# A change to a kernel

A Trainium2 kernel in raw Bass. Each change is traced through the code before it is run; then its result is given, and at the end why.

## The inputs

From the reference program:

~~~python
kernel_name = 'mk_xattn_ffn_d4_seqx_r4_4601e8'
~~~

The reference program's inputs, by name, type and shape:

~~~text
x: float32 [8, 512, 256]
ctx_1024: float32 [8, 512, 256]
mask_BxS2_if0: int32 [8, 512]
mask_Bx1x1xS2_bf1: bool [8, 1, 1, 512]
L0_xattn_Wk: float32 [256, 256]
L0_xattn_bk: float32 [256]
L0_xattn_Wv: float32 [256, 256]
L0_xattn_bv: float32 [256]
L0_xattn_Wq: float32 [256, 256]
L0_xattn_bq: float32 [256]
L0_xattn_Woff: float32 [80, 256]
L0_xattn_boff: float32 [80]
L0_xattn_Wo: float32 [256, 256]
L0_xattn_bo: float32 [256]
L0_ffn_router_w: float32 [256, 14]
L0_ffn_w1: float32 [14, 256, 512]
L0_ffn_b1: float32 [14, 512]
L0_ffn_w2: float32 [14, 512, 256]
L0_ffn_b2: float32 [14, 256]
L1_xattn_Wq: float32 [256, 256]
L1_xattn_bq: float32 [256]
L1_xattn_Wk: float32 [256, 256]
L1_xattn_bk: float32 [256]
L1_xattn_Wv: float32 [256, 256]
L1_xattn_bv: float32 [256]
L1_xattn_Wo: float32 [256, 256]
L1_xattn_bo: float32 [256]
L1_ffn_w1: float32 [1024, 256]
L1_ffn_b1: float32 [1024]
L1_ffn_w2: float32 [256, 1024]
L1_ffn_b2: float32 [256]
L2_xattn_W_Q: float32 [256, 1024]
L2_xattn_W_K: float32 [256, 1024]
L2_xattn_W_V: float32 [256, 1024]
L2_xattn_W_O: float32 [1024, 256]
L2_ffn_W_r: float32 [256, 256]
L2_ffn_W_k: float32 [256, 256]
L2_ffn_W_v: float32 [256, 256]
L2_ffn_mu_r: float32 [256]
L2_ffn_mu_k: float32 [256]
L3_xattn_Wq: float32 [256, 256]
L3_xattn_bq: float32 [256]
L3_xattn_Wk: float32 [256, 256]
L3_xattn_bk: float32 [256]
L3_xattn_Wv: float32 [256, 256]
L3_xattn_bv: float32 [256]
L3_xattn_Wo: float32 [256, 256]
L3_xattn_bo: float32 [256]
L3_ffn_g1: float32 [256]
L3_ffn_w_qkv: float32 [256, 768]
L3_ffn_w_o: float32 [256, 256]
L3_ffn_g2: float32 [256]
L3_ffn_w_router: float32 [256, 8]
L3_ffn_w1: float32 [8, 256, 512]
L3_ffn_w2: float32 [8, 512, 256]
~~~

## The kernel

This version passes the check below. Parts that the changes do not touch are left out, as marked.

~~~python
from contextlib import ExitStack
import concourse.bass as bass
from concourse import mybir
F32 = mybir.dt.float32
BF16 = mybir.dt.bfloat16
I32 = mybir.dt.int32
U32 = mybir.dt.uint32
ACT = mybir.ActivationFunctionType
ALU = mybir.AluOpType
AX_X = mybir.AxisListType.X
P = 128
B, S, D = 8, 512, 256
QT = S // P
TILES = B * QT
DK = D // P
H = 16
SLOT = 32
LN_EPS = 1e-5
RMS_EPS = 1e-6
NEG = -1e30
# ... lines 21 to 26 left out
        self.nc, self.ctx, self.dram = nc, ctx, dram
        self.n = 0
        def sb(name, shape, dt=F32):
            return ctx.enter_context(nc.sbuf_tensor(name, shape, dt))
        self.x = sb("x_res", [P, TILES, D])
        self.nT = sb("normed_T", [P, DK, B * S])
        self.ctxT = sb("ctx_T", [P, DK, B * S])
        self.ident = sb("ident", [P, P])
        self.ones = sb("ones", [P, P])
        self.eps = sb("eps", [P, 2])
        self.stage_sems = []
    def sem(self, name):
        self.n += 1
        self.stage_sems.append(self.nc.alloc_semaphore(name=f"{name}_{self.n}"))
        return self.stage_sems[-1]
    def end_stage(self):
        self.nc.clear_and_free_semaphores(self.stage_sems)
        self.nc.all_engine_barrier()
        self.stage_sems = []
def batch_cols(b):
    return bass.ds(b * S, S)
# ... lines 48 to 51 left out
        def _(sp):
            sp.dma_start(C.x[:], C.dram["x"].rearrange("b (t p) d -> p (b t) d", p=P)).then_inc(loaded, 16)
            sp.dma_start(C.ctxT[:], C.dram["ctx_T"].rearrange("(k p) t -> p k t", p=P)).then_inc(loaded, 16)
            sp.wait_ge(loaded, 32)
        @block.gpsimd
        def _(pool):
            nc.gpsimd.memset(C.ones[:], 1.0).then_inc(memset_done, 1)
            nc.gpsimd.memset(C.eps[:, 0:1], LN_EPS).then_inc(made, 1)
            nc.gpsimd.memset(C.eps[:, 1:2], RMS_EPS).then_inc(made, 1)
            pool.wait_ge(memset_done, 1)
            nc.gpsimd.affine_select(out=C.ident[:], in_=C.ones[:], compare_op=ALU.is_equal, fill=0.0, base=0,
                                    pattern=[[-1, P]], channel_multiplier=1).then_inc(made, 1)
    C.end_stage()
def norm_stage(nc, C, keep=None, gain=None, layer=True, src=None):
    src = C.x if src is None else src
    uid = C.n
    with ExitStack() as ctx:
        def sb(name, shape, dt=F32):
            return ctx.enter_context(nc.sbuf_tensor(f"{name}_{uid}", shape, dt))
# ... lines 71 to 77 left out
        turned = [ctx.enter_context(nc.psum_tensor(f"turned{i}_{uid}", [P, S], F32)) for i in range(2 * DK)]
# ... lines 79 to 84 left out
                def _(sp):
                    sp.dma_start(gain_row[:], gain.partition_broadcast(P)).then_inc(gain_loaded, 16)
# ... lines 87 to 136 left out
            def _(pe):
                with pe.Fori(0, B // 2) as pair:
                    for u in range(2):
                        b = pair * 2 + u
                        pe.wait_ge(normed_ready, b + 1)
                        pe.wait_ge(copied, pair * 2)
                        for k in range(DK):
                            for t in range(QT):
                                ins = nc.tensor.transpose(turned[2 * u + k][:, t * P:(t + 1) * P],
                                                          normed[:, u, t, k * P:(k + 1) * P], C.ident[:])
                        ins.then_inc(turned_ready, 1)
# ... lines 148 to 166 left out
        def _(sp):
            sp.dma_start(C.dram["out"].rearrange("b (t p) d -> p (b t) d", p=P), C.x[:]).then_inc(stored, 16)
            sp.wait_ge(stored, 16)
def attention_stage(nc, C, w, hd, cross=True, causal=False, rope=False, biased=False, masked=False, res=None):
    res = C.x if res is None else res
    uid = C.n
# ... lines 173 to 175 left out
    U = HG * QT
    VC = HG * hd
    KO = H * hd // P
    scale = float(hd) ** -0.5
    kvT = C.ctxT if cross else C.nT
    with ExitStack() as ctx:
        def sb(name, shape, dt=F32):
            return ctx.enter_context(nc.sbuf_tensor(f"{name}_{uid}", shape, dt))
        def psum(name, n):
            return [ctx.enter_context(nc.psum_tensor(f"{name}{i}_{uid}", [P, 512], F32)) for i in range(n)]
# ... lines 186 to 189 left out
        wo = sb("w_o", [P, KO, D])
# ... lines 191 to 193 left out
        kv_chunk = sb("kv_chunk", [P, DK, S])
        probs = [sb(f"probs{i}", [P, S]) for i in range(3)]
        probsT = [sb(f"probsT{i}", [P, S]) for i in range(2)]
        neg_max = sb("neg_max", [P, 4])
        sums = [sb(f"sums{u}", [P, U]) for u in range(2)]
        recip = sb("recip", [P, U])
        heads = sb("heads_out", [P, QT, H * hd])
        headsT = sb("heads_out_T", [P, KO, S])
        added = sb("added", [P, D])
        if rope:
            cos, sin = sb("cos", [P, S]), sb("sin", [P, S])
            turn_a, turn_b = sb("turn_a", [P, S]), sb("turn_b", [P, S])
        if biased:
            bq, bk = sb("b_q", [P, G]), sb("b_k", [P, G])
            bv, bo = sb("b_v", [P, H * hd]), sb("b_o", [P, D])
        if masked:
            mask_in = sb("mask_in", [1, B * S], mybir.dt.uint8)
            mask = sb("mask_bias", [1, B * S])
            mask_slot = sb("mask_slot", [1, P])
        if causal:
            future = sb("future", [P, P])
        ps_proj, ps_s, ps_t, ps_o = psum("ps_proj", 2), psum("ps_scores", 2), psum("ps_turned", 2), psum("ps_out", 2)
        weights, prepared = C.sem("weights"), C.sem("prepared")
        kv_staged, w_staged, projected = C.sem("kv_staged"), C.sem("w_staged"), C.sem("projected")
        q_ready, v_ready = C.sem("q_ready"), C.sem("v_ready")
        scored, maxed, exp_done = C.sem("scored"), C.sem("maxed"), C.sem("exp_done")
        turned, copied, summed = C.sem("turned"), C.sem("copied"), C.sem("summed")
        normalised, headsT_turned, headsT_copied = C.sem("normalised"), C.sem("headsT_turned"), C.sem("headsT_copied")
        out_ready, out_taken = C.sem("out_ready"), C.sem("out_taken")
        loads = [(w_all[m], w[m].rearrange("(c p) n -> p c n", p=P)) for m in names]
# ... lines 224 to 233 left out
        def keys(t):
            return (t + 1) * P if causal else S
# ... lines 236 to 239 left out
            def _(sp):
                for to, of in loads:
                    sp.dma_start(to[:], of).then_inc(weights, 16)
            @block.gpsimd
            def _(pool):
                pool.wait_ge(weights, 16 * len(loads))
                with pool.Fori(0, B) as b:
                    pool.wait_ge(projected, b * G)
                    nc.gpsimd.tensor_copy(kv_chunk[:], kvT[:, :, batch_cols(b)]).then_inc(kv_staged, 1)
                    with pool.Fori(0, G // 2) as pair:
                        for u in range(2):
                            g = pair * 2 + u
                            pool.wait_ge(projected, b * G + pair * 2)
                            for m in names:
                                nc.gpsimd.tensor_copy(w_g[m][u][:], w_all[m][:, :, bass.ds(g * P, P)]) \
                                    .then_inc(w_staged, 1)
# ... lines 256 to 427 left out
def stage_tensors(nc, ctx, uid):
    def sb(name, shape, dt=F32):
        return ctx.enter_context(nc.sbuf_tensor(f"{name}_{uid}", shape, dt))
    def psum(name, n, dt=F32):
        return [ctx.enter_context(nc.psum_tensor(f"{name}{i}_{uid}", [P, 2048 // mybir.dt.size(dt)], dt)) for i in range(n)]
    return sb, psum
def channel_mix_stage(nc, C, w):
    with ExitStack() as ctx:
        sb, psum = stage_tensors(nc, ctx, C.n)
        wr, wk, wv = (sb(n, [P, DK, D]) for n in ("w_r", "w_k", "w_v"))
        mu, rest = sb("mu", [P, 2, DK]), sb("one_less_mu", [P, 2, DK])
# ... lines 439 to 442 left out
        ps_k, ps_o = psum("ps_k", 2 * DK), psum("ps_rv", QT)
        weights, mixed_ready, k_ready = C.sem("weights"), C.sem("mixed_ready"), C.sem("k_ready")
        k_acted, out_ready, gate_ready, out_taken = C.sem("k_acted"), C.sem("out_ready"), C.sem("gate_ready"), C.sem("out_taken")
        with nc.Block() as block:
            @block.sync
            def _(sp):
                for to, of in ((wr, w["r"]), (wk, w["k"]), (wv, w["v"])):
                    sp.dma_start(to[:], of.rearrange("(c p) n -> p c n", p=P)).then_inc(weights, 16)
                sp.dma_start(mu[:], w["mu"]).then_inc(weights, 16)
# ... lines 452 to 509 left out
            def _(act):
                with act.Fori(0, B // 2) as pair:
                    for u in range(2):
                        b = pair * 2 + u
                        for t in range(QT):
                            act.wait_ge(out_ready, b * QT + t + 1)
                            if t >= 2:
                                act.wait_ge(out_taken, b * QT + t - 1)
                            else:
                                act.wait_ge(out_taken, b * QT)
                            nc.scalar.activation(gate[:, t % 2, :], ps_o[t][:, :D], ACT.Sigmoid).then_inc(gate_ready, 1)
    C.end_stage()
def router_stage(nc, C, w, experts, share, capacity=None, add=None):
    E, N = experts, TILES * experts
    BITS = 30
    with ExitStack() as ctx:
        sb, psum = stage_tensors(nc, ctx, C.n)
# ... lines 527 to 539 left out
            before, zeros = sb("before", [P, E, TILES]), sb("zeros", [P, TILES])
            lower = sb("lower", [P, P])
        ps_l, ps_t, ps_c, ps_e = psum("ps_logits", 2), psum("ps_turned", 2), psum("ps_counts", 1), psum("ps_equal", 2)
        weights, logitsT_ready, logitsT_copied = C.sem("weights"), C.sem("logitsT_ready"), C.sem("logitsT_copied")
        turned, taken, less_max, exp_ready = C.sem("turned"), C.sem("taken"), C.sem("less_max"), C.sem("exp_ready")
        counts_ready, counted, zeroed = C.sem("counts_ready"), C.sem("counted"), C.sem("zeroed")
        loads = [(wr, w["router"].rearrange("(c p) e -> p c e", p=P)), (first, w["first"].partition_broadcast(P))]
# ... lines 547 to 554 left out
            def _(sp):
                for to, of in loads:
                    sp.dma_start(to[:], of).then_inc(weights, 16)
            @block.gpsimd
            def _(pool):
                nc.gpsimd.memset(logitsT[:], 0.0).then_inc(zeroed, 1)
            @block.scalar
            def _(act):
                act.wait_ge(zeroed, 1)
                with act.Fori(0, B // 2) as pair:
                    for u in range(2):
                        b = pair * 2 + u
                        act.wait_ge(logitsT_ready, b + 1)
                        nc.scalar.activation(logitsT[:E, u, :], ps_l[u][:E, :], ACT.Copy).then_inc(logitsT_copied, 1)
                act.wait_ge(less_max, 1)
                nc.scalar.activation(probs[:], probs[:], ACT.Exp).then_inc(exp_ready, 1)
# ... lines 571 to 686 left out
def experts_stage(nc, C, w1, w2, experts, share, func, b1=None, b2=None):
    E, FK = experts, FFN // P
    with ExitStack() as ctx:
        sb, psum = stage_tensors(nc, ctx, C.n)
# ... lines 691 to 695 left out
            biased = sb("biased", [P, 2, D])
        ps_h, ps_y = psum("ps_hidden", FK), psum("ps_out", QT)
        loaded = [C.sem(f"expert_loaded{u}") for u in range(2)]
        hid_ready, hid_acted, out_ready, out_taken = C.sem("hid_ready"), C.sem("hid_acted"), C.sem("out_ready"), C.sem("out_taken")
# ... lines 700 to 702 left out
            def _(sp):
                with sp.Fori(0, E // 2) as pair:
                    for u in range(2):
                        e = pair * 2 + u
                        sp.wait_ge(out_taken, pair * (2 * B * QT))
                        sp.dma_start(w1_e[u][:], w1[e].rearrange("(c p) f -> p c f", p=P)).then_inc(loaded[u], 16)
                        sp.dma_start(w2_e[u][:], w2[e].rearrange("(c p) n -> p c n", p=P)).then_inc(loaded[u], 16)
                        if b1 is not None:
                            sp.dma_start(b1_e[u][:], b1[e]).then_inc(loaded[u], 16)
                            sp.dma_start(b2_e[u][:], b2[e].partition_broadcast(P)).then_inc(loaded[u], 16)
# ... lines 713 to 770 left out
def quantised_stage(nc, C, w):
    F = 1024
    FK = F // P
    with ExitStack() as ctx:
        sb, psum = stage_tensors(nc, ctx, C.n)
# ... lines 776 to 791 left out
        ident16 = sb("ident16", [P, P], BF16)
# ... lines 793 to 799 left out
        ps_h, ps_o = psum("ps_hidden", 4), psum("ps_out", 2)
# ... lines 801 to 805 left out
        hq_ready, out_ready, out_taken = C.sem("hq_ready"), C.sem("out_ready"), C.sem("out_taken")
# ... lines 807 to 811 left out
        def bias(dve, b, scale, inv, tmp):
# ... lines 813 to 820 left out
        with nc.Block() as block:
            @block.sync
            def _(sp):
                sp.dma_start(w1[:], w["w1"].rearrange("(c p) d -> p c d", p=P)).then_inc(loaded, 16)
                sp.dma_start(w2[:], w["w2"].rearrange("(c p) f -> p c f", p=P)).then_inc(loaded, 16)
                sp.dma_start(b1[:], w["b1"]).then_inc(loaded, 16)
                sp.dma_start(b2[:], w["b2"]).then_inc(loaded, 16)
            @block.gpsimd
            def _(pool):
                for i in range(2):
                    pool.wait_ge(top_ready, i + 1)
                    nc.gpsimd.partition_all_reduce(top_all[:, i:i + 1], top[:], P, bass.bass_isa.ReduceOp.max) \
                        .then_inc(top_reduced, 1)
            @block.vector
            def _(dve):
# ... lines 836 to 894 left out
                with dve.Fori(0, B // 2) as pair:
                    for u in range(2):
# ... lines 897 to 902 left out
                        for t in range(QT):
# ... lines 904 to 908 left out
                            x_tile = C.x[:, b * QT + t, :]
# ... lines 910 to 912 left out
            def _(act):
# ... lines 914 to 922 left out
                for c in range(DK):
                    with act.Fori(0, B // 2) as pair:
                        for u in range(2):
                            b = pair * 2 + u
                            act.wait_ge(n_ready, pair * 2 + c * B)
                            nc.scalar.activation(relu_n[:, u, :], C.nT[:, c, batch_cols(b)], ACT.Relu,
                                                 scale=r_in[:, 0:1]).then_inc(relu_ready, 1)
                act.wait_ge(scales_ready, 1)
                with act.Fori(0, B) as b:
                    for f in range(FK):
# ... lines 933 to 937 left out
                        nc.scalar.activation(relu_h[:, f % 2, :], ps_h[f % 4][:], ACT.Relu, scale=q_scale[:, f:f + 1],
                                             bias=q_bias[:, f:f + 1]).then_inc(relu2_ready, 1)
# ... lines 940 to 993 left out
def deformable_stage(nc, C, w):
    HD, ROWS = D // H, S + 1
    N = H * NK
    HALF = H // 2
    NH = HALF * NK
    PAIR = 4 * HD
    with ExitStack() as ctx:
        sb, psum = stage_tensors(nc, ctx, C.n)
        table = [nc.dram_tensor(f"kv_table{u}", [H * ROWS, PAIR], F32, kind="Internal").ap() for u in range(2)]
        wkv, wq, wo = sb("w_kv", [P, DK, 2 * D]), sb("w_q", [P, DK, D]), sb("w_o", [P, DK, D])
        woff = sb("w_off", [P, DK, N])
        bkv, bq, bo = sb("b_kv", [P, 2 * D]), sb("b_q", [P, D]), sb("b_o", [P, D])
        bq_col, boff = sb("b_q_col", [P, DK]), sb("b_off", [P, N])
        shift, row = sb("shift", [P, N]), sb("row", [P, N])
        mask_in, unmasked = sb("mask_in", [P, B, QT], I32), sb("unmasked", [P, B, QT])
        places = sb("places", [P, QT])
        length, inv_length, neg_length = sb("length", [P, B]), sb("inv_length", [P, B]), sb("neg_length", [P, B])
        n_chunk, kv_chunk = sb("n_chunk", [P, DK, S]), sb("kv_chunk", [P, DK, S])
# ... lines 1012 to 1023 left out
        zeros = sb("zeros", [H, PAIR])
        heads, headsT = sb("heads_out", [P, QT, D]), sb("heads_out_T", [P, DK, S])
        added = sb("added", [P, D])
        ps_kv, ps_q, ps_qT = psum("ps_kv", 2), psum("ps_q", 2), psum("ps_qT", 2)
        ps_off, ps_o = psum("ps_off", 1), psum("ps_out", 1)
# ... lines 1029 to 1040 left out
        out_ready, out_taken = C.sem("out_ready"), C.sem("out_taken")
        loads = [(wkv, w["wkv"].rearrange("(c p) n -> p c n", p=P)), (wq, w["wq"].rearrange("(c p) n -> p c n", p=P)),
# ... lines 1043 to 1049 left out
        with nc.Block() as block:
            @block.sync
            def _(sp):
# ... lines 1053 to 1059 left out
                with sp.Fori(0, B // 2) as pair:
                    for u in range(2):
                        b = pair * 2 + u
                        sp.wait_ge(kv_taken, (b + 1) * QT)
                        for t in range(QT):
                            for ahead in range(2):
                                sp.dma_start(table_of(u, ahead)[t * P:(t + 1) * P],
                                             kv[u][:, t, :].rearrange("p (h c) -> p h c", h=H)).then_inc(table_written[u], 16)
                sp.wait_ge(table_written[0], B // 2 * 32 * QT)
                sp.wait_ge(table_written[1], B // 2 * 32 * QT)
            @block.gpsimd
            def _(pool):
                nc.gpsimd.memset(zeros[:], 0.0).then_inc(zeroed, 1)
                nc.gpsimd.iota(places[:], [[P, QT]], base=0, channel_multiplier=1,
                               allow_small_or_imprecise_dtypes=True).then_inc(places_ready, 1)
                with pool.Fori(0, B // 2) as pair:
                    for u in range(2):
                        with pool.Fori(0, QT // 2) as tpair:
                            for v in range(2):
# ... lines 1079 to 1081 left out
                                for half in range(2):
                                    pool.wait_ge(got_used[half], tile)
                                    pool.wait_ge(borders, 64)
                                    pool.sem_inc(gathers_begun, 1)
# ... lines 1086 to 1092 left out
            def _(act):
                act.wait_ge(loaded, 16 * len(loads))
                with act.Fori(0, B) as b:
# ... lines 1096 to 1104 left out
                    for half in range(2 * QT):
                        act.wait_ge(shifted, b * (2 * QT) + half + 1)
                        nc.scalar.activation(score[:], score[:], ACT.Exp).then_inc(exp_ready, 1)
            @block.tensor
            def _(pe):
                pe.wait_ge(loaded, 16 * len(loads))
                pe.wait_ge(parts_ready, 1)
                nc.tensor.matmul(ps_off[0][:, :B], C.ones[:], length[:], start=True, stop=True).then_inc(length_ready, 1)
                pe.wait_ge(parts_ready, 2)
                with pe.Fori(0, B) as b:
# ... lines 1115 to 1148 left out
                    for t in range(QT):
# ... lines 1150 to 1154 left out
                        ins.then_inc(out_ready, 1)
            @block.vector
            def _(dve):
                dve.wait_ge(loaded, 16 * len(loads))
# ... lines 1159 to 1169 left out
                with dve.Fori(0, B // 2) as pair:
                    for u in range(2):
                        b = pair * 2 + u
                        now = bass.ds(b, 1)
                        dve.wait_ge(table_written[u], pair * (32 * QT))
                        for t in range(QT):
# ... lines 1176 to 1178 left out
                            nc.vector.tensor_tensor(q[u][:, t, :], ps_q[t % 2][:, :D], bq[:], ALU.add).then_inc(q_taken, 1)
# ... lines 1180 to 1217 left out
                        for t in range(QT):
                            tile = b * QT + t
                            for half in range(2):
                                own = slice(half * NH, (half + 1) * NH)
                                dve.wait_ge(gathered[half], (tile + 1) * (16 * NH))
                                pairs = got[half][:]
                                by = lambda m: m[u][:, t, own].unsqueeze(2).broadcast_to([P, NH, 2 * HD])
# ... lines 1225 to 1258 left out
                        dve.sem_inc(sampled, 1)
                        for c in range(DK):
                            dve.wait_ge(headsT_turned, b * DK + c + 1)
                            nc.vector.tensor_copy(headsT[:, c, :], ps_qT[c][:]).then_inc(headsT_copied, 1)
                        for t in range(QT):
                            dve.wait_ge(out_ready, b * QT + t + 1)
                            nc.vector.tensor_tensor(added[:], ps_o[0][:, :D], bo[:], ALU.add).then_inc(out_taken, 1)
                            dve.drain()
                            x_tile = C.x[:, b * QT + t, :]
# ... lines 1268 to 1273 stand in the diff
        share = ctx.enter_context(nc.sbuf_tensor("share", [P, TILES, E0], F32))
        share0, share3 = share, share[:, :, :E3]
        y = C.ctxT[:].rearrange("p c (t d) -> p (c t) d", d=D)
        def cross(l, hd, **more):
            norm_stage(nc, C)
            w = {n: d[f"{l}_w{n}"] for n in "qkvo"}
# ... lines 1280 to 1287 stand in the diff
            experts_stage(nc, C, d["L0_w1"], d["L0_w2"], E0, share0, ACT.Gelu, d["L0_b1"], d["L0_b2"])
        def ffn1():
            norm_stage(nc, C)
            quantised_stage(nc, C, dict(w1=d["L1_w1"], w2=d["L1_w2"], b1=d["L1_b1"], b2=d["L1_b2"]))
        def ffn2():
            norm_stage(nc, C)
# ... lines 1294 to 1301 stand in the diff
            experts_stage(nc, C, d["L3_w1"], d["L3_w2"], E3, share3, ACT.Relu)
        load_stage(nc, C)
        steps = {
            "L0x": lambda: (norm_stage(nc, C), deformable_stage(nc, C, {n: d[f"L0_{n}"] for n in (
                "wkv", "bkv", "wq", "bq", "bq_col", "woff", "boff", "shift", "wo", "bo", "mask", "row")})),
# ... lines 1307 to 1309 left out
            "L2x": lambda: cross("L2", 64),
            "L2f": ffn2,
            "L3x": lambda: cross("L3", 16, biased=True, masked=True),
            "L3f": ffn3,
        }
# ... lines 1315 to 1343 stand in the diff
    o["L0_bq_col"] = a["L0_xattn_bq"].reshape(DK, P).T
    o["L0_woff"], o["L0_boff"] = a["L0_xattn_Woff"].T, a["L0_xattn_boff"]
    o["L0_wo"], o["L0_bo"] = a["L0_xattn_Wo"].T, a["L0_xattn_bo"]
    o["L0_mask"] = a["mask_BxS2_if0"].reshape(B, QT, P).transpose(2, 0, 1)
    o["L0_shift"] = np.tile(np.arange(-NK // 2, NK + -NK // 2, dtype=np.float32), H)
# ... lines 1349 to 1352 left out
    o["L1_w1"], o["L1_w2"] = a["L1_ffn_w1"], a["L1_ffn_w2"]
    o["L1_b1"], o["L1_b2"] = a["L1_ffn_b1"].reshape(-1, P).T, a["L1_ffn_b2"].reshape(-1, P).T
    o["L2_wr"], o["L2_wk2"], o["L2_wv2"] = (a[f"L2_ffn_W_{n}"].T for n in "rkv")
    o["L2_mu"] = np.stack([a[f"L2_ffn_mu_{n}"].reshape(DK, P).T for n in "rk"], axis=1)
# ... lines 1357 to 1374 stand in the diff
def kernel(**inputs):
    import numpy as np
    import concourse.bacc as bacc
    from concourse.bass_utils import run_bass_kernel_spmd
# ... lines 1379 to 1384 left out
~~~

## The check

Each version is built for the chip and then run in the instruction-level simulator with its race detector on. The run must end, and the outputs must be finite and agree with the reference within bounds. A version can fail by a data race, a semaphore race, a deadlock, NaN or inf, wrong values, a read of memory that it has not written, or a refusal by the build. The simulator fills memory that was never written with NaN and refuses most reads of bytes that still belong to an earlier tile.

## Change 1, to the kernel above

~~~diff
--- before.py
+++ after.py
@@ -1268,6 +1268,397 @@
                             nc.vector.tensor_tensor(x_tile, x_tile, added[:], ALU.add)
                             dve.drain()
     C.end_stage()
+def stacked_attention_stage(nc, C, w, cross=True, causal=False, rope=False, biased=False, masked=False, res=None):
+    res = C.x if res is None else res
+    uid = C.n
+    HD = D // H
+    HH, HQ = H // DK, H // DK // 2
+    U = HQ * QT
+    Q_PARTS, K_PARTS = (0, 0, 1, 1, 0, 2), (0, 1, 0, 1, 2, 0)
+    MAX_ROW = 6 * HD + int(masked)
+    ROWS = MAX_ROW + 3
+    VW = HD + 1
+    scale = float(HD) ** -0.5
+    kvT = C.ctxT if cross else C.nT
+    USES0, USES1 = (3, 2) if rope else (2, 1)
+    STACKS = 12 * HQ + int(masked)
+    with ExitStack() as ctx:
+        sb, psum = stage_tensors(nc, ctx, uid)
+        names = ["q", "k", "v"] + (["q_swap", "k_swap"] if rope else [])
+        W = {m: sb(f"w_{m}", [P, DK, D]) for m in names}
+        wo = sb("w_o", [P, DK, D])
+        kv_chunk = sb("kv_chunk", [P, DK, S])
+        full = {m: sb(f"{m}_full", [P, S]) for m in "qk"}
+        rest = sb("rest", [P, S])
+        parts = {m: [sb(f"{m}_parts{c}", [P, 3, S], BF16) for c in range(DK)] for m in "qk"}
+        stack = {m: [sb(f"{m}_stack{c}", [P, HH, S], BF16) for c in range(DK)] for m in "qk"}
+        v = [sb(f"v{c}", [P, QT, HH, VW]) for c in range(DK)]
+        neg_max = [sb(f"neg_max{x}", [P, P]) for x in range(2)]
+        max_rest = sb("max_rest", [U, P])
+        max_parts = [sb(f"max_parts{x}", [U, 3, P], BF16) for x in range(2)]
+        exps = [sb(f"exps{i}", [P, QT, S]) for i in range(2)]
+        recip = sb("recip", [P, HQ, QT])
+        heads, headsT = sb("heads_out", [P, QT, D]), sb("heads_out_T", [P, DK, S])
+        added = sb("added", [P, D])
+        if rope:
+            cos, sin = sb("cos", [P, S]), sb("sin", [P, S])
+            turn_a, turn_b = sb("turn_a", [P, S]), sb("turn_b", [P, S])
+        if biased:
+            bq, bk = sb("b_q", [P, DK]), sb("b_k", [P, DK])
+            bv, bo = sb("b_v", [P, D]), sb("b_o", [P, D])
+        if masked:
+            mask_in = sb("mask_in", [1, B * S], mybir.dt.uint8)
+            mask = sb("mask_bias", [1, B * S], BF16)
+        if causal:
+            future = sb("future", [P, 2, P])
+            future16, ident16 = sb("future16", [P, 2, P], BF16), sb("ident16", [P, P], BF16)
+        ps_p, ps_s, ps_t = psum("ps_proj", 2), psum("ps_scores", 2), psum("ps_scores_T", 2)
+        ps_m, ps_o = psum("ps_max", 1)[0], psum("ps_out", 1)[0]
+        weights, prepared, cleared = C.sem("weights"), C.sem("prepared"), C.sem("cleared")
+        kv_staged = C.sem("kv_staged")
+        q_projected, k_projected, v_projected = C.sem("q_projected"), C.sem("k_projected"), C.sem("v_projected")
+        taken0, taken1, v_ready = C.sem("bank0_taken"), C.sem("bank1_taken"), C.sem("v_ready")
+        full_ready, q_split, k_split = C.sem("full_ready"), C.sem("q_split"), C.sem("k_split")
+        stacked = [C.sem(f"stacked{g}") for g in range(4)]
+        scored, maxed, max_turned, max_split = C.sem("scored"), C.sem("maxed"), C.sem("max_turned"), C.sem("max_split")
+        max_stacked = [C.sem(f"max_stacked{x}") for x in range(2)]
+        scored_T, exp_done, roped = C.sem("scored_T"), C.sem("exp_done"), C.sem("roped")
+        summed, normalised = C.sem("summed"), C.sem("normalised")
+        turned, headsT_ready, out_ready = C.sem("turned"), C.sem("headsT_ready"), C.sem("out_ready")
+        loads = [(W[m], w[m].rearrange("(c p) n -> p c n", p=P)) for m in names]
+        loads += [(wo, w["o"].rearrange("(c p) n -> p c n", p=P))]
+        if rope:
+            loads += [(cos, w["cos"]), (sin, w["sin"])]
+        if biased:
+            loads += [(bq, w["bq"]), (bk, w["bk"]),
+                      (bv, w["bv"].partition_broadcast(P)), (bo, w["bo"].partition_broadcast(P))]
+        if masked:
+            loads += [(mask_in, w["mask"])]
+        if causal:
+            loads += [(future, w["future"])]
+        def keys(t):
+            return (t + 1) * P if causal else S
+        def first_query(t):
+            return t * P if causal else 0
+        def steps(eng, project, values, quad, output):
+            for c in range(DK):
+                project(0, c, USES0 * c, USES1 * c)
+                values(0, c, USES0 * c)
+            quad(None, (0, 0))
+            quad(None, (0, 1))
+            def batch(b, last):
+                more = 0 if last else 1
+                per0, per1 = DK * USES0 + 3, DK * USES1 + 3
+                at0, at1 = DK * USES0 + b * per0, DK * USES1 + b * per1
+                for c in range(DK):
+                    if more:
+                        project(b + 1, c, at0 + c * USES0, at1 + c * USES1)
+                    for x in range(2):
+                        g = 2 * c + x
+                        ahead = (b, g + 2) if g < 2 else ((b + 1, g - 2) if more else None)
+                        quad((b, g), ahead)
+                    if more:
+                        values(b + 1, c, at0 + c * USES0)
+                output(b, at0 + more * DK * USES0, at1 + more * DK * USES1)
+            with eng.Fori(0, B - 1) as b:
+                batch(b, False)
+            batch(B - 1, True)
+        with nc.Block() as block:
+            @block.sync
+            def _(sp):
+                for to, of in loads:
+                    sp.dma_start(to[:], of).then_inc(weights, 16)
+                sp.wait_ge(cleared, 8)
+                if masked:
+                    sp.wait_ge(prepared, 1)
+                def stack_quad(b, g, halves):
+                    c, x = g // 2, g % 2
+                    own = slice(x * HQ, (x + 1) * HQ)
+                    sp.wait_ge(k_split, halves)
+                    sp.wait_ge(q_split, halves)
+                    for m, order in (("q", Q_PARTS), ("k", K_PARTS)):
+                        for i, part in enumerate(order):
+                            for h in range(x * HQ, (x + 1) * HQ):
+                                sp.dma_start(stack[m][c][i * HD:(i + 1) * HD, h, :],
+                                             parts[m][c][h * HD:(h + 1) * HD, part, :]).then_inc(stacked[g], 16)
+                    if masked:
+                        sp.dma_start(stack["k"][c][6 * HD:6 * HD + 1, own, :],
+                                     mask[:, batch_cols(b)].unsqueeze(1).broadcast_to([1, HQ, S])).then_inc(stacked[g], 16)
+                def quad(now, ahead):
+                    if now is not None:
+                        done = sp.snap((now[0] * 4 + now[1] + 1) * U)
+                        halves = sp.snap((now[0] + 1) * DK + now[1] // 2 + 1)
+                    if ahead is not None:
+                        quads = sp.snap(ahead[0] * 4 + ahead[1] + 1)
+                    if now is None:
+                        stack_quad(0, ahead[1], 1)
+                        stack_quad(0, ahead[1] + 2, 2)
+                    elif not (isinstance(now[0], int) and now[0] == B - 1):
+                        sp.wait_ge(scored_T, done)
+                        stack_quad(now[0] + 1, now[1], halves)
+                    if ahead is not None:
+                        c, x = ahead[1] // 2, ahead[1] % 2
+                        sp.wait_ge(max_split, quads)
+                        for i in range(3):
+                            sp.dma_start(stack["q"][c][MAX_ROW + i:MAX_ROW + i + 1, x * HQ:(x + 1) * HQ, :]
+                                         ,
+                                         max_parts[x][:, i, :]).then_inc(max_stacked[x], 16)
+                none = lambda *a: None
+                steps(sp, none, none, quad, none)
+            @block.gpsimd
+            def _(pool):
+                pool.wait_ge(weights, 16 * len(loads))
+                def project(b, c, at0, at1):
+                    if c == 0:
+                        pool.wait_ge(v_projected, b * DK)
+                        nc.gpsimd.tensor_copy(kv_chunk[:], kvT[:, :, batch_cols(b)]).then_inc(kv_staged, 1)
+                    n = b * DK + c
+                    for m, split in (("q", q_split), ("k", k_split)):
+                        pool.wait_ge(full_ready, 2 * n + (1 if m == "q" else 2))
+                        nc.gpsimd.tensor_tensor(rest[:], full[m][:], parts[m][c][:, 0, :], ALU.subtract)
+                        pool.drain()
+                        nc.gpsimd.tensor_copy(parts[m][c][:, 1, :], rest[:])
+                        pool.drain()
+                        nc.gpsimd.tensor_tensor(parts[m][c][:, 2, :], rest[:], parts[m][c][:, 1, :], ALU.subtract)
+                        pool.drain().then_inc(split, 1)
+                none = lambda *a: None
+                steps(pool, project, none, none, none)
+            @block.tensor
+            def _(pe):
+                pe.wait_ge(weights, 16 * len(loads))
+                pe.wait_ge(prepared, 1)
+                pe.wait_ge(cleared, 8)
+                pe.sem_inc(summed, 1)
+                def matmuls(bank, m, c, rhs, done):
+                    for i in range(DK):
+                        ins = nc.tensor.matmul(bank[:], W[m][:, i, c * P:(c + 1) * P], rhs(i), start=(i == 0),
+                                               stop=(i == DK - 1))
+                    if done is not None:
+                        ins.then_inc(done, 1)
+                def project(b, c, at0, at1):
+                    of_n = lambda i: C.nT[:, i, batch_cols(b)]
+                    of_kv = lambda i: kvT[:, i, batch_cols(b)]
+                    pe.wait_ge(taken0, at0)
+                    if rope:
+                        pe.wait_ge(taken1, at1)
+                        matmuls(ps_p[0], "q", c, of_n, None)
+                        matmuls(ps_p[1], "q_swap", c, of_n, q_projected)
+                        pe.wait_ge(taken0, at0 + 1)
+                        pe.wait_ge(taken1, at1 + 1)
+                        matmuls(ps_p[0], "k", c, of_kv, None)
+                        matmuls(ps_p[1], "k_swap", c, of_kv, k_projected)
+                    else:
+                        matmuls(ps_p[0], "q", c, of_n, q_projected)
+                        pe.wait_ge(taken1, at1)
+                        matmuls(ps_p[1], "k", c, of_kv, k_projected)
+                def values(b, c, at0):
+                    pe.wait_ge(taken0, at0 + USES0 - 1)
+                    pe.wait_ge(kv_staged, b + 1)
+                    for t in range(QT):
+                        for i in range(DK):
+                            ins = nc.tensor.matmul(ps_p[0][:, t * P:(t + 1) * P], kv_chunk[:, i, t * P:(t + 1) * P],
+                                                   W["v"][:, i, c * P:(c + 1) * P], start=(i == 0), stop=(i == DK - 1))
+                    ins.then_inc(v_projected, 1)
+                def scores(b, g, h):
+                    c, x, hh = g // 2, g % 2, (g % 2) * HQ + h
+                    for t in range(QT):
+                        unit = (b * 4 + g) * U + h * QT + t
+                        pe.wait_ge(maxed, unit)
+                        if h == 0 and t == 0:
+                            pe.wait_ge(stacked[g], (b + 1) * (16 * STACKS))
+                        ins = nc.tensor.matmul(ps_s[t % 2][:, :keys(t)], stack["q"][c][:MAX_ROW, hh, t * P:(t + 1) * P],
+                                               stack["k"][c][:MAX_ROW, hh, :keys(t)], start=True, stop=not causal)
+                        if causal:
+                            ins = nc.tensor.matmul(ps_s[t % 2][:, t * P:keys(t)], ident16[:], future16[:, 0, :],
+                                                   start=False, stop=True)
+                        ins.then_inc(scored, 1)
+                def scores_T(b, g, h):
+                    c, x, hh = g // 2, g % 2, (g % 2) * HQ + h
+                    for t in range(QT):
+                        unit = (b * 4 + g) * U + h * QT + t
+                        pe.wait_ge(exp_done, unit)
+                        if h == 0 and t == 0:
+                            pe.wait_ge(max_stacked[x], (b * DK + c + 1) * 48)
+                        q0 = first_query(t)
+                        ins = nc.tensor.matmul(ps_t[t % 2][:, q0:], stack["k"][c][:ROWS, hh, t * P:(t + 1) * P],
+                                               stack["q"][c][:ROWS, hh, q0:], start=True, stop=not causal)
+                        if causal:
+                            ins = nc.tensor.matmul(ps_t[t % 2][:, q0:q0 + P], ident16[:], future16[:, 1, :],
+                                                   start=False, stop=True)
+                        ins.then_inc(scored_T, 1)
+                def sums(b, g, h):
+                    c, hh = g // 2, (g % 2) * HQ + h
+                    m = b * 4 + g
+                    if h == 0:
+                        pe.wait_ge(normalised, m)
+                        pe.wait_ge(v_ready, b * DK + c + 1)
+                    pe.wait_ge(exp_done, m * U + (h + 1) * QT + 1)
+                    for t in range(QT):
+                        n = keys(t) // P
+                        for i in range(n):
+                            at = (h * QT + t) * VW
+                            ins = nc.tensor.matmul(ps_o[:, at:at + VW], exps[h % 2][:, i, t * P:(t + 1) * P],
+                                                   v[c][:, i, hh, :], start=(i == 0), stop=(i == n - 1))
+                    ins.then_inc(summed, 1)
+                def quad(now, ahead):
+                    for h in range(HQ):
+                        if now is not None:
+                            scores_T(*now, h)
+                        if ahead is not None:
+                            scores(*ahead, h)
+                        if now is not None and h:
+                            sums(*now, h - 1)
+                    if ahead is not None:
+                        m = ahead[0] * 4 + ahead[1]
+                        pe.wait_ge(maxed, (m + 1) * U + 1)
+                        pe.wait_ge(max_split, m)
+                        nc.tensor.transpose(ps_m[:, :P], neg_max[ahead[1] % 2][:], C.ident[:]).then_inc(max_turned, 1)
+                    if now is not None:
+                        sums(*now, HQ - 1)
+                def output(b, at0, at1):
+                    taken = (taken0, taken1)
+                    for c in range(DK):
+                        pe.wait_ge(taken[c], (at0, at1)[c])
+                        pe.wait_ge(normalised, (b + 1) * 4)
+                        for t in range(QT):
+                            ins = nc.tensor.transpose(ps_p[c][:, t * P:(t + 1) * P], heads[:, t, c * P:(c + 1) * P],
+                                                      C.ident[:])
+                        ins.then_inc(turned, 1)
+                    for t in range(QT):
+                        pe.wait_ge(headsT_ready, b + 1)
+                        pe.wait_ge(taken[t % 2], (at0, at1)[t % 2] + 1 + t // 2)
+                        for c in range(DK):
+                            ins = nc.tensor.matmul(ps_p[t % 2][:, :D], headsT[:, c, t * P:(t + 1) * P], wo[:, c, :],
+                                                   start=(c == 0), stop=(c == DK - 1))
+                        ins.then_inc(out_ready, 1)
+                none = lambda *a: None
+                steps(pe, project, values, quad, output)
+            @block.scalar
+            def _(act):
+                act.wait_ge(prepared, 1)
+                act.sem_inc(exp_done, 1)
+                def scored_before(b, c):
+                    return 0 if isinstance(b, int) and b == 0 else (b - 1) * (4 * U) + (2 * c + 2) * U
+                def project(b, c, at0, at1):
+                    n = b * DK + c
+                    for i, (m, ready, by, bank, taken) in enumerate((("q", q_projected, scale, 0, taken0),
+                                                                     ("k", k_projected, 1.0, 1, taken1))):
+                        split = q_split if m == "q" else k_split
+                        act.wait_ge(split, n)
+                        act.wait_ge(scored, scored_before(b, c))
+                        if rope:
+                            act.wait_ge(roped, 2 * n + i + 1)
+                            nc.scalar.activation(parts[m][c][:, 0, :], full[m][:], ACT.Copy).then_inc(full_ready, 1)
+                        else:
+                            act.wait_ge(ready, n + 1)
+                            args = dict(scale=by, bias=(bq if m == "q" else bk)[:, c:c + 1] if biased else 0.0)
+                            nc.scalar.activation(full[m][:], ps_p[bank][:], ACT.Identity, **args)
+                            nc.scalar.activation(parts[m][c][:, 0, :], ps_p[bank][:], ACT.Identity, **args).then_inc(taken, 1)
+                            act.drain().then_inc(full_ready, 1)
+                def quad(now, ahead):
+                    if now is None:
+                        return
+                    b, g = now
+                    m = b * 4 + g
+                    for h in range(HQ):
+                        for t in range(QT):
+                            unit = m * U + h * QT + t
+                            act.wait_ge(scored_T, unit + 1)
+                            if t == 0:
+                                act.wait_ge(summed, m * HQ + h)
+                            q0 = first_query(t)
+                            nc.scalar.activation(exps[h % 2][:, t, q0:], ps_t[t % 2][:, q0:], ACT.Exp).then_inc(exp_done, 1)
+                def output(b, at0, at1):
+                    for c in range(DK):
+                        act.wait_ge(turned, b * DK + c + 1)
+                        nc.scalar.activation(headsT[:, c, :], ps_p[c][:], ACT.Copy).then_inc((taken0, taken1)[c], 1)
+                    act.drain().then_inc(headsT_ready, 1)
+                none = lambda *a: None
+                steps(act, project, none, quad, output)
+            @block.vector
+            def _(dve):
+                dve.wait_ge(weights, 16 * len(loads))
+                if masked:
+                    nc.vector.tensor_scalar(mask[:], mask_in[:], 1.0, -NEG, ALU.subtract, ALU.mult)
+                if biased:
+                    nc.vector.tensor_scalar(bq[:], bq[:], scale, None, ALU.mult)
+                if causal:
+                    nc.vector.tensor_copy(future16[:], future[:])
+                    nc.vector.tensor_copy(ident16[:], C.ident[:])
+                dve.drain().then_inc(prepared, 2)
+                for c in range(DK):
+                    for m in "qk":
+                        nc.vector.memset(stack[m][c][6 * HD:6 * HD + 4], 1.0).then_inc(cleared, 1)
+                    nc.vector.memset(v[c][:, :, :, HD:], 1.0).then_inc(cleared, 1)
+                    nc.vector.memset(neg_max[c][:], 0.0).then_inc(cleared, 1)
+                dve.drain()
+                dve.sem_inc(maxed, 1)
+                def project(b, c, at0, at1):
+                    if rope:
+                        n = b * DK + c
+                        for i, (m, ready, by) in enumerate((("q", q_projected, scale), ("k", k_projected, 1.0))):
+                            dve.wait_ge(ready, n + 1)
+                            dve.wait_ge(q_split if m == "q" else k_split, n)
+                            nc.vector.scalar_tensor_tensor(out=turn_a[:], in0=ps_p[0][:], scalar=by, in1=cos[:],
+                                                           op0=ALU.mult, op1=ALU.mult).then_inc(taken0, 1)
+                            nc.vector.scalar_tensor_tensor(out=turn_b[:], in0=ps_p[1][:], scalar=by, in1=sin[:],
+                                                           op0=ALU.mult, op1=ALU.mult).then_inc(taken1, 1)
+                            dve.drain()
+                            nc.vector.tensor_tensor(full[m][:], turn_a[:], turn_b[:], ALU.add).then_inc(roped, 1)
+                            dve.drain()
+                def values(b, c, at0):
+                    dve.wait_ge(v_projected, b * DK + c + 1)
+                    of = ps_p[0][:].rearrange("p (t h d) -> p t h d", t=QT, h=HH)
+                    if biased:
+                        by = bv[:, c * P:(c + 1) * P].rearrange("p (h d) -> p h d", h=HH).unsqueeze(1) \
+                            .broadcast_to([P, QT, HH, HD])
+                        nc.vector.tensor_tensor(v[c][:, :, :, :HD], of, by, ALU.add).then_inc(v_ready, 1)
+                    else:
+                        nc.vector.tensor_copy(v[c][:, :, :, :HD], of).then_inc(v_ready, 1)
+                    dve.drain().then_inc(taken0, 1)
+                def quad(now, ahead):
+                    if ahead is not None:
+                        b, g = ahead
+                        m, x = b * 4 + g, g % 2
+                        for h in range(HQ):
+                            for t in range(QT):
+                                dve.wait_ge(scored, m * U + h * QT + t + 1)
+                                nc.vector.tensor_reduce(neg_max[x][:, h * QT + t:h * QT + t + 1],
+                                                        ps_s[t % 2][:, :keys(t)], AX_X, ALU.max, negate=True).then_inc(maxed, 1)
+                        dve.wait_ge(max_turned, m + 1)
+                        dve.wait_ge(max_stacked[x], (b * DK + g // 2) * 48)
+                        nc.vector.tensor_copy(max_parts[x][:, 0, :], ps_m[:U, :P])
+                        dve.drain()
+                        nc.vector.tensor_tensor(max_rest[:], ps_m[:U, :P], max_parts[x][:, 0, :], ALU.subtract)
+                        dve.drain()
+                        nc.vector.tensor_copy(max_parts[x][:, 1, :], max_rest[:])
+                        dve.drain()
+                        nc.vector.tensor_tensor(max_parts[x][:, 2, :], max_rest[:], max_parts[x][:, 1, :], ALU.subtract)
+                        dve.drain().then_inc(max_split, 1)
+                    if now is not None:
+                        b, g = now
+                        dve.wait_ge(summed, (b * 4 + g + 1) * HQ + 1)
+                        of = ps_o[:, :U * VW].rearrange("p (h t w) -> p h t w", h=HQ, t=QT)
+                        nc.vector.reciprocal(recip[:], of[:, :, :, HD])
+                        dve.drain()
+                        to = heads[:, :, g * HQ * HD:(g + 1) * HQ * HD].rearrange("p t (h d) -> p t h d", h=HQ)
+                        nc.vector.tensor_tensor(to, of.rearrange("p h t w -> p t h w")[:, :, :, :HD],
+                                                recip[:].rearrange("p h t -> p t h").unsqueeze(3).broadcast_to([P, QT, HQ, HD]),
+                                                ALU.mult).then_inc(normalised, 1)
+                def output(b, at0, at1):
+                    for t in range(QT):
+                        dve.wait_ge(out_ready, b * QT + t + 1)
+                        x_tile = res[:, b * QT + t, :]
+                        taken = (taken0, taken1)[t % 2]
+                        if biased:
+                            nc.vector.tensor_tensor(added[:], ps_p[t % 2][:, :D], bo[:], ALU.add).then_inc(taken, 1)
+                            dve.drain()
+                            nc.vector.tensor_tensor(x_tile, x_tile, added[:], ALU.add)
+                            dve.drain()
+                        else:
+                            nc.vector.tensor_tensor(x_tile, x_tile, ps_p[t % 2][:, :D], ALU.add).then_inc(taken, 1)
+                steps(dve, project, values, quad, output)
+    C.end_stage()
 def build(nc, d, stages=None):
     with ExitStack() as ctx:
         C = Core(nc, ctx, d)
@@ -1280,8 +1671,11 @@
             if more.get("biased"):
                 w.update({n: d[f"{l}_{n}"] for n in ("bq", "bk", "bv", "bo")})
             if more.get("masked"):
-                w.update(mask=d["mask"], mask_slot=d["mask_slot"])
-            attention_stage(nc, C, w, hd, **more)
+                w["mask"] = d["mask"]
+            if hd == 16:
+                stacked_attention_stage(nc, C, w, **more)
+            else:
+                attention_stage(nc, C, w, hd, **more)
         def ffn0():
             norm_stage(nc, C)
             router_stage(nc, C, dict(router=d["L0_router"], first=d["first0"]), E0, share0)
@@ -1294,8 +1688,8 @@
             channel_mix_stage(nc, C, dict(r=d["L2_wr"], k=d["L2_wk2"], v=d["L2_wv2"], mu=d["L2_mu"]))
         def ffn3():
             norm_stage(nc, C, keep=y, gain=d["L3_g1"])
-            attention_stage(nc, C, {n: d[f"L3f_{n}"] for n in ("q", "k", "q_swap", "k_swap", "v", "o", "cos", "sin", "future")},
-                            16, cross=False, causal=True, rope=True, res=y)
+            stacked_attention_stage(nc, C, {n: d[f"L3f_{n}"] for n in ("q", "k", "q_swap", "k_swap", "v", "o", "cos", "sin", "future")},
+                                    cross=False, causal=True, rope=True, res=y)
             norm_stage(nc, C, gain=d["L3_g2"], layer=False, src=y)
             router_stage(nc, C, dict(router=d["L3_router"], first=d["first3"], lower=d["lower"]), E3, share3,
                          capacity=CAP, add=y)
@@ -1315,29 +1709,19 @@
         for name in stages or steps:
             steps[name]()
         store_stage(nc, C)
-def slots(w):
-    import numpy as np
-    out = np.zeros((w.shape[0], H, SLOT), w.dtype)
-    out[:, :, :16] = w.reshape(w.shape[0], H, 16)
-    return out.reshape(w.shape[0], H * SLOT)
-def slot_bias(b):
-    return slots(b[None])[0].reshape(4, P).T
 def lay_out(a):
     import numpy as np
     o = {"x": a["x"], "ctx_T": a["ctx_1024"].reshape(B * S, D).T}
     for l in ("L1", "L3"):
-        o[f"{l}_wq"] = slots(a[f"{l}_xattn_Wq"].T)
-        o[f"{l}_wk"] = slots(a[f"{l}_xattn_Wk"].T)
+        o[f"{l}_wq"] = a[f"{l}_xattn_Wq"].T
+        o[f"{l}_wk"] = a[f"{l}_xattn_Wk"].T
         o[f"{l}_wv"] = a[f"{l}_xattn_Wv"].T
         o[f"{l}_wo"] = a[f"{l}_xattn_Wo"].T
-        o[f"{l}_bq"] = slot_bias(a[f"{l}_xattn_bq"])
-        bk = slots(a[f"{l}_xattn_bk"][None])[0].reshape(4, P).T
-        o[f"{l}_bk"] = bk
+        o[f"{l}_bq"], o[f"{l}_bk"] = (a[f"{l}_xattn_b{n}"].reshape(DK, P).T for n in "qk")
         o[f"{l}_bv"], o[f"{l}_bo"] = a[f"{l}_xattn_bv"], a[f"{l}_xattn_bo"]
     for n in "qkvo":
         o[f"L2_w{n}"] = a[f"L2_xattn_W_{n.upper()}"]
     o["mask"] = a["mask_Bx1x1xS2_bf1"].reshape(1, B * S).view(np.uint8)
-    o["mask_slot"] = np.tile(np.eye(1, SLOT, 16, dtype=np.float32), (1, 4))
     o["L0_wkv"] = np.concatenate([a[f"L0_xattn_W{n}"].T.reshape(D, H, 16) for n in "kv"], axis=2).reshape(D, 2 * D)
     o["L0_bkv"] = np.concatenate([a[f"L0_xattn_b{n}"].reshape(H, 16) for n in "kv"], axis=1).reshape(2 * D)
     o["L0_wq"], o["L0_bq"] = a["L0_xattn_Wq"].T, a["L0_xattn_bq"]
@@ -1357,18 +1741,18 @@
     o["L3_g1"], o["L3_g2"] = a["L3_ffn_g1"], a["L3_ffn_g2"]
     q, k, v = np.split(a["L3_ffn_w_qkv"], 3, axis=1)
     swap = np.arange(D) ^ 1
-    o["L3f_q"], o["L3f_k"], o["L3f_q_swap"], o["L3f_k_swap"] = slots(q), slots(k), slots(q[:, swap]), slots(k[:, swap])
+    o["L3f_q"], o["L3f_k"], o["L3f_q_swap"], o["L3f_k_swap"] = q, k, q[:, swap], k[:, swap]
     o["L3f_v"], o["L3f_o"] = v, a["L3_ffn_w_o"]
     o["L3_w1"], o["L3_w2"] = a["L3_ffn_w1"], a["L3_ffn_w2"]
     theta = np.float32(10000.0) ** (np.float32(-2.0) * (np.arange(8, dtype=np.float32) / np.float32(16)))
     angle = (np.arange(S, dtype=np.float32)[:, None] * theta[None, :]).astype(np.float32)
-    feature = np.arange(P) % SLOT
-    inside = (feature < 16)[:, None]
-    pair = np.minimum(feature, 15) // 2
+    feature = np.arange(P) % 16
+    pair = feature // 2
     sign = np.where(feature % 2 == 0, -1.0, 1.0)[:, None]
-    o["L3f_cos"] = (np.cos(angle).T[pair] * inside).astype(np.float32)
-    o["L3f_sin"] = (np.sin(angle).T[pair] * sign * inside).astype(np.float32)
-    o["L3f_future"] = (np.triu(np.ones((P, P)), 1) * NEG).astype(np.float32)
+    o["L3f_cos"] = (np.cos(angle).T[pair]).astype(np.float32)
+    o["L3f_sin"] = (np.sin(angle).T[pair] * sign).astype(np.float32)
+    later = np.triu(np.ones((P, P)), 1)
+    o["L3f_future"] = (np.stack([later, later.T], axis=1) * NEG).astype(np.float32)
     o["lower"] = np.triu(np.ones((P, P), np.float32), 1)
     o["first0"], o["first3"] = np.arange(E0, 0, -1, dtype=np.float32), np.arange(E3, 0, -1, dtype=np.float32)
     return {k: np.ascontiguousarray(v) for k, v in o.items()}
~~~

### Trace

1. The diff in order.
- Hunk 1 adds `stacked_attention_stage`: bf16 `parts` and `stack`, `v` with a ones column, `neg_max`, `max_parts`, `exps`; PSUM `ps_p`, `ps_s`, `ps_t` (2 each), `ps_m`, `ps_o`; about 30 semaphores.
- Hunk 2: `cross` passes `w["mask"]` and dispatches hd 16 to the new stage.
- Hunk 3: `ffn3` calls it with causal and rope.
- Hunks 4 and 5: `slots` and `mask_slot` go, weights become plain D columns, cos/sin use period 16, `future` becomes [P,2,P].

2. Constants. HD=16, HH=8, HQ=4, U=16, VW=17. `MAX_ROW` is 96 or 97 and `ROWS` 99 or 100. PSUM is 2+2+2+1+1 = 8 banks, all 8. `ps_o` uses 16*17 = 272 of 512 columns.

3. Does SBUF fit? Persistent: 3*32768 + 512 + 512 + 8 = 99336, plus share at 128*E0. Causal/rope stage: weights 12288, kv_chunk 4096, full 4096, rest 2048, parts 12288, stack 32768, v 4352, neg_max 1024, max_rest 512, max_parts 1536, exps 16384, recip 64, heads and headsT 8192, added 1024, cos/sin/turn 8192, future and bf16 copies 1792: 110656. Sum 209992 + 128*E0. Biased and masked: 110656 - 4096 - 8192 - 1792 + 12288 (masks) + 2064 = 110928; sum 210264 + 128*E0. The Trainium skill's SBUF page leaves about 208 KiB (about 212,800), so E0 up to 19 fits. E0 is in left-out lines; 8 experts would make 211288. Tight, not shown to fail.

4. Stack rows. q parts (0,0,1,1,0,2) against k parts (0,1,0,1,2,0) give the six leading products. `memset(stack[m][c][6 * HD:6 * HD + 4], 1.0)` fills 96..99, starting at a quadrant. Masked: q row 96 is 1 and k row 96 is mask; q 97..99 are max parts against k ones. Unmasked: q 96..98. Everything up to ROWS is written.

5. Stacking counts. One quad issues 2*6*4 = 48 DMAs, plus one mask: STACKS. PE waits `(b + 1) * (16 * STACKS)`, a full total. Batch b+1 is issued only after `scored_T` reaches (4b+g+1)*16, so increments do not mix. The max rows add 3*16 = 48 per use, matching both waits.

6. The max DMA: destination [1,4,512] from source [16,128]. Both hold 2048 elements; source partition h*4+t, column p, lands at head h, query t*128+p if flattened in order. Does the builder insist on equal shapes? The printed lines and the Trainium skill do not say. The destination stays on one partition with ordinary free dims, so its addressing is legal. This stays open as a build risk.

7. Parts reuse. ACT waits `split >= n`, then `scored_before`. For batch 1, c=0 that is 32: quads 0 and 1 of batch 0 scored, which means their stack DMAs landed. For c=1 it is 64; PE issued (0,2) and (0,3) as the ahead quads of the preceding half. The last produced batch is 7, from b=6: 6*64+32 and 6*64+64. Pool's parts 1 and 2 follow `full_ready`, and Pool drains between its dependent operations. SP waits on split before reading.

8. Bank counts, no rope: `taken0` per batch is 2*2+3 = 7, `taken1` 2+3 = 5. Prologue leaves 4 and 2. Trip 0 begins at 4; projections reach 8; output transposes at 8, then out matmuls wait 9 and 10, and the end is 11 = 4+7. The middle trip b=3 starts at 25 and the last batch at 4+49 = 53, with output at 53. Rope: USES 3 and 2, per0 9, per1 7; values wait at0+2, after q and k. ACT and DVE both increment, but PE waits each use before the next, so no count can be met by the other increment.

9. Sentinels. `maxed` starts at 1 after a drain: unit 2 waits for 2, reduction 0, the same bank. `exp_done` likewise guards `ps_t`. `summed` starts at 1: exps for global head n wait n, so head n-2 is summed, the same `exps` slot. sums wait m*16+(h+1)*4+1, all of head h. `prepared` rises by 2 at once and the waits ask 1.

10. Cycle hunt. PE at h=2, t=2 needs exp (2,0), which needs sum 0; PE issued that at h=1. PE transposes `neg_max` before the final sums; DVE takes the ahead quad before normalising, the same order. SP waits `scored_T` of now before serving max rows of ahead; PE needs those only next quad or later. Splits for b+1 come from projects placed before that quad in every engine. At b=7 SP skips restacking through the int test; g=2,3 have ahead None. No cycle appears.

11. Other reuse. `max_parts[x]` waits for earlier 48s; `ps_m` for `max_split >= m`; `neg_max[x]` was transposed before DVE passed `max_turned`. `v[c]` for b+1 is written after DVE waited on the sums of quad 2c+1. `heads` is rewritten after output(b). `headsT` is rewritten after `turned` of b+1, which in PE order follows the out matmuls. `kv_chunk` waits `v_projected >= b * DK`. `ps_o` groups run one at a time, so start flags clearing the bank's bits keep finished data, as the PSUM page states.

12. Causal values. For scores, `later` masks key > query. For scores_T, `later.T[k,q]` is 1 when k > q. `start=False` adds on just-written columns. sums for query t use key blocks 0..t, whose exps cover columns from i*P, so nothing unwritten is read. Mask: (m-1)*1e30 is 0 or -1e30, finite in bf16. DVE scales bq before `prepared`, and ACT's affine multiplies by scale.

13. Operands. Each DVE operation has at most one PSUM input; patterns have three free dims at most. Pool touches SBUF only. DVE's dependent chains carry drains: recip, max_rest, turn_a, added. HWDGE copies cast nothing (bf16 to bf16). Weight layouts match: column c*128+h*16 is head 8c+h, and output goes to g*64.

14. Weighing. Nothing traced fails. The riskiest new access is the parts overwrite under stack DMAs, closed by `act.wait_ge(scored, scored_before(b, c))`. What remains is the shape of the max DMA and SBUF tightness, both build matters. The forecast is a pass, with a build refusal the main alternative.

Verdict before the run: it passes the check (chance of passing: 72 in 100).

### Result

The version passed the check.

## Why change 1 passed

A near version failed with a semaphore race:

~~~text
SemaphoreRace: PE (I-4347) waits for semaphore $113 stacked0_82 >= 768, which can be met by SP (I-3740) (incremented it to 16), SP (I-3741) (incremented it to 32), SP (I-3742) (incremented it to 48), SP (I-3743) (incremented it to 64), SP (I-3744) (incremented it to 80), SP (I-3745) (incremented it to 96), SP (I-3746) (incremented it to 112), SP (I-3747) (incremented it to 128), SP (I-3748) (incremented it to 144), SP (I-3749) (incremented it to 160), SP (I-3750) (incremented it to 176), SP (I-3751) (incremented it to 192), SP (I-3752) (incremented it to 208), SP (I-3753) (incremented it to 224), SP (I-3754) (incremented it to 240), SP (I-3755) (incremented it to 256), SP (I-3756) (increment [cut]
~~~

From that version to this one:

~~~diff
--- before.py
+++ after.py
@@ -1320,5 +1320,5 @@
         taken0, taken1, v_ready = C.sem("bank0_taken"), C.sem("bank1_taken"), C.sem("v_ready")
         full_ready, q_split, k_split = C.sem("full_ready"), C.sem("q_split"), C.sem("k_split")
-        stacked = [C.sem(f"stacked{x}") for x in range(2)]
+        stacked = [C.sem(f"stacked{g}") for g in range(4)]
         scored, maxed, max_turned, max_split = C.sem("scored"), C.sem("maxed"), C.sem("max_turned"), C.sem("max_split")
         max_stacked = [C.sem(f"max_stacked{x}") for x in range(2)]
@@ -1381,8 +1381,8 @@
                             for h in range(x * HQ, (x + 1) * HQ):
                                 sp.dma_start(stack[m][c][i * HD:(i + 1) * HD, h, :],
-                                             parts[m][c][h * HD:(h + 1) * HD, part, :]).then_inc(stacked[x], 16)
+                                             parts[m][c][h * HD:(h + 1) * HD, part, :]).then_inc(stacked[g], 16)
                     if masked:
                         sp.dma_start(stack["k"][c][6 * HD:6 * HD + 1, own, :],
-                                     mask[:, batch_cols(b)].unsqueeze(1).broadcast_to([1, HQ, S])).then_inc(stacked[x], 16)
+                                     mask[:, batch_cols(b)].unsqueeze(1).broadcast_to([1, HQ, S])).then_inc(stacked[g], 16)
                 def quad(now, ahead):
                     if now is not None:
@@ -1466,5 +1466,5 @@
                         pe.wait_ge(maxed, unit)
                         if h == 0 and t == 0:
-                            pe.wait_ge(stacked[x], (b * DK + c + 1) * (16 * STACKS))
+                            pe.wait_ge(stacked[g], (b + 1) * (16 * STACKS))
                         ins = nc.tensor.matmul(ps_s[t % 2][:, :keys(t)], stack["q"][c][:MAX_ROW, hh, t * P:(t + 1) * P],
                                                stack["k"][c][:MAX_ROW, hh, :keys(t)], start=True, stop=not causal)
~~~

The easiest place to break is the start. `quad(None, (0, 0))` makes SP run `stack_quad(0, ahead[1], 1)` and then `stack_quad(0, ahead[1] + 2, 2)`, with no wait on the first quad's DMAs. Unmasked, each quad is 2 × 6 × 4 = 48 DMAs, worth 768.

In the near version both quads incremented `stacked[x]`, because quads 0 and 2 share x = 0. Up to 96 DMAs could then feed `stacked0_82`, so PE's wait for 768 could be filled partly by quad 2 while rows of quad 0 were still missing. The message shows that wait on `stacked0_82 >= 768`. Its list is cut, so that quad 2's increments are among those it names is likely.

Here `stacked = [C.sem(f"stacked{g}") for g in range(4)]` gives each quad its own count, and `pe.wait_ge(stacked[g], (b + 1) * (16 * STACKS))` asks for everything issued on it so far. The next batch of the same quad is issued only after `sp.wait_ge(scored_T, done)`, which PE reaches after its wait on `stacked[g]`.

`max_stacked[x]` is still shared, but DVE waits for the earlier 48s before it rewrites `max_parts[x]`, and SP waits on `max_split` before sending them. The deciding rule is in the message and the Trainium skill's DMA page: DMAs in flight together on one semaphore can satisfy a wait meant for the earlier one.

On a chip. No chip run of this version is shown, and a pass in the simulator leaves that open.

The trace in hindsight. The forecast was right. Step 5 decided it: 48 DMAs per quad, a wait for the full total, and batch b+1 held by `scored_T`. It did not look at the prologue, where quads 0 and 2 are issued without a wait on quad 0's DMAs between them; only the per-g semaphores keep those apart. Step 11 covers the shared `max_stacked` through `max_parts[x]`. Step 14 named the `parts` overwrite as the riskiest access, while the near run points at the stacking semaphore. The result settles the doubt of step 6, since the [16,128] source into a one-partition destination was accepted, and that of step 3: the tensors fit with E0 as it stands in the left-out lines.

To carry over. When a change issues groups of DMAs ahead of their consumer, check in the prologue as well as the loop that no second group can increment the semaphore of a group whose total is still being waited for, unless its increments are ordered after all of that group's.
